# A change to a kernel

A Trainium2 kernel in raw Bass. Each change is traced through the code before it is run; then its result is given, and at the end why.

## The inputs

The reference program's inputs, by name, type and shape:

~~~text
L0_attn_x: float32 [16, 1024, 256]
L0_attn_W_omega: float32 [256, 256]
L0_attn_b_omega: float32 [256]
L0_attn_log_scale: float32 [256]
L0_attn_ln_gamma: float32 [1024]
L0_attn_ln_beta: float32 [1024]
L0_attn_W1: float32 [512, 1024]
L0_attn_b1: float32 [512]
L0_attn_W2: float32 [256, 512]
L0_attn_b2: float32 [256]
L0_ffn_W1: float32 [1024, 256]
L0_ffn_b1: float32 [1024]
L0_ffn_W2: float32 [256, 1024]
L0_ffn_b2: float32 [256]
~~~

## The kernel

This version passes the check below. Parts that the changes do not touch are left out, as marked.

~~~python
from contextlib import ExitStack
import concourse.bass as bass
from concourse import mybir
ALU = mybir.AluOpType
ACT = mybir.ActivationFunctionType
AX = mybir.AxisListType
F32 = mybir.dt.float32
F16 = mybir.dt.float16
BF16 = mybir.dt.bfloat16
U32 = mybir.dt.uint32
ABSMAX = bass.bass_isa.ReduceOp.absmax
P = 128
# ... lines 13 to 20 left out
def phase_mixer_layer(nc, x, w_omega, b_omega, log_scale, ln_gamma, ln_beta, w1, b1, w2, b2,
                      f_w1, f_b1, f_w2, f_b2, pos_table, out):
    BATCH, SEQ, D = x.shape
    E1, C = w1.shape
    F = f_w1.shape[0]
    CH = 512
    NT = CH // P
    CHUNKS = BATCH * SEQ // CH
    KD, KC, KE, KF = D // P, C // P, E1 // P, F // P
    PER_SEQ = SEQ // CH
    assert PER_SEQ == 2 and KD == 2 and C == 4 * D and KE == 4 and KF == 8
    SLOTS = 4
    LAG = 3
# ... lines 34 to 36 left out
    with ctx:
        def sb(name, shape, dt=F32):
            return ctx.enter_context(nc.sbuf_tensor(name, shape, dt))
        def sem(name):
            return ctx.enter_context(nc.semaphore(name))
# ... lines 42 to 46 left out
        wo_hi = sb("wo_hi", [P, KD, D], F16)
        wo_lo = sb("wo_lo", [P, KD, D], F16)
        w1_hi = sb("w1_hi", [P, KC, E1], F16)
        w1_lo = sb("w1_lo", [P, KC, E1], F16)
        w2_hi = sb("w2_hi", [P, KE, D], F16)
        w2_lo = sb("w2_lo", [P, KE, D], F16)
        fw1_t = sb("fw1_t", [P, KD, F], F16)
        fw2_t = sb("fw2_t", [P, KF, D], F16)
# ... lines 55 to 66 left out
        fb1 = sb("fb1", [P, KF])
        relu_bias = sb("relu_bias", [P, KF])
# ... lines 69 to 107 left out
        turned1 = sb("turned1", [P, 2, KD, CH], F16)
# ... lines 109 to 118 left out
        mr_carry = sb("mr_carry", [P, KD, 1])
        mi_carry = sb("mi_carry", [P, KD, 1])
        rr = sb("rr", [P, KD, CH])
        ri = sb("ri", [P, KD, CH])
        qa = sb("qa", [P, KD, CH])
        qb = sb("qb", [P, KD, CH])
        xs = qb[:, :, :].rearrange("p k n -> p (k n)").rearrange("p (t d) -> p t d", d=D)
        sqr = sb("sqr", [P, KD, CH])
        rb = sb("rb", [P, CH])
        q_hi = sqr[:, 1, 0:CH // 2].bitcast(F16)
        q_lo = sqr[:, 1, CH // 2:CH].bitcast(F16)
        ones_h = sb("ones_h", [P, P], F16)
        turned2 = sb("turned2", [P, 2, KD, CH], F16)
        h2, l2 = turned2[:, 0], turned2[:, 1]
        rows1 = xs2[:, :, :].bitcast(F16).rearrange("p t (i d) -> p t i d", i=2)
        rows2 = sb("rows2", [P, NT, 2, D], F16)
        ident_h = rows2[:, 0, 0, 0:P]
        minus_ident_h = rows2[:, 0, 0, P:2 * P]
        minus_down = rows2[:, 0, 1].bitcast(BF16).rearrange("p (i q) -> p i q", q=P)
        KB = 256
        arena = sb("arena", [P, 64 * KB])
        ch = arena[:, 0:16 * KB].bitcast(F16).rearrange("p (b k n) -> p b k n", b=2, k=KC)
        cl = arena[:, 16 * KB:32 * KB].bitcast(F16).rearrange("p (b k n) -> p b k n", b=2, k=KC)
        z = arena[:, 32 * KB:40 * KB].rearrange("p (k n) -> p k n", k=KE)
        gh = arena[:, 40 * KB:44 * KB].bitcast(F16).rearrange("p (k n) -> p k n", k=KE)
        gl = arena[:, 44 * KB:48 * KB].bitcast(F16).rearrange("p (k n) -> p k n", k=KE)
        rf = arena[:, 48 * KB:56 * KB].rearrange("p (k n) -> p k n", k=SLOTS)
        rh = arena[:, 56 * KB:60 * KB].bitcast(F16).rearrange("p (k n) -> p k n", k=SLOTS)
        rl = arena[:, 60 * KB:64 * KB].bitcast(F16).rearrange("p (k n) -> p k n", k=SLOTS)
        w1_in = arena[:, 32 * KB:48 * KB].rearrange("p (m c) -> p m c", m=KE)
        w1_halves = [arena[:, 8 * KB:16 * KB].rearrange("p (m c) -> p m c", m=KE // 2),
                     x1[:, :, :, :].rearrange("p b t d -> p (b t d)").rearrange("p (m c) -> p m c", m=KE // 2)]
        w1_gamma = [w1_halves[m // 2][:, m % 2] for m in range(KE)]
        gamma_rows = arena[:, 16 * KB:20 * KB]
        beta_rows = arena[:, 20 * KB:24 * KB]
        w_tmp = arena[:, 24 * KB:28 * KB]
        fw2_in = arena[:, 48 * KB:56 * KB].rearrange("p (m f) -> p m f", m=KD)
        fw1_in = arena[:, 56 * KB:64 * KB].rearrange("p (m d) -> p m d", m=KF)
        fw1_signs = x1[:, :, :, :].rearrange("p b t d -> p (b t d)").bitcast(F16)\
            .rearrange("p (s m d) -> p s m d", s=2, m=KF)
        fw2_signs = arena[:, 56 * KB:64 * KB].bitcast(F16).rearrange("p (s m f) -> p s m f", s=2, m=KD)
# ... lines 160 to 162 left out
        ps = ctx.enter_context(nc.psum_tensor("ps", [P, 8, CH], F32))
        ps_rows_a = ps[:, 0:2, :].rearrange("p b (t d) -> p (b t) d", d=D)
# ... lines 165 to 176 left out
        p_fw2 = sem("p_fw2")
# ... lines 178 to 199 left out
        p_tern = sem("p_tern")
# ... lines 201 to 203 left out
        p_plain = sem("p_plain")
# ... lines 205 to 223 left out
        rr_done, ri_done = sem("rr_done"), sem("ri_done")
        ch_done = [sem(f"ch_done{i}") for i in range(4)]
        cl_done = [sem(f"cl_done{i}") for i in range(4)]
# ... lines 227 to 234 left out
        gh_done = [sem(f"gh_done{m}") for m in range(KE)]
        gl_done = [sem(f"gl_done{m}") for m in range(KE)]
        w2_done, x1_done = sem("w2_done"), sem("x1_done")
        bn2_done, mv2_done, ve2_done = sem("bn2_done"), sem("mv2_done"), sem("ve2_done")
        rs2_done, xs2_done = sem("rs2_done"), sem("xs2_done")
        h2_done, l2_done = sem("h2_done"), sem("l2_done")
        turn2_begun, turned2_done = sem("turn2_begun"), sem("turned2_done")
        h1_done, l1_done = sem("h1_done"), sem("l1_done")
        turn1_begun, turned1_done = sem("turn1_begun"), sem("turned1_done")
        f1_done = sem("f1_done")
        relu_done = sem("relu_done")
        rh_done = sem("rh_done")
# ... lines 247 to 252 stand in the diff
                if not isinstance(even, int):
                    for plus in range(7):
                        self.value(1, plus)
                    for plus in (0, 16, 32, 48):
                        self.value(8, plus)
            def value(self, times, plus):
                if isinstance(self.even, int):
                    return times * self.even + plus
                if (times, plus) not in self.held:
                    self.held[times, plus] = self.eng.snap(self.eng.to_reg(self.even * times + plus))
                return self.held[times, plus]
        class Step:
# ... lines 265 to 269 left out
        class Chunk:
            def __init__(self, counts, more):
                self.counts, self.more = counts, more
                self.index = counts.even + more
                self.b = more % 2
            def exists(self):
                return not isinstance(self.index, int) or 0 <= self.index < CHUNKS
# ... lines 277 to 279 left out
        def need(eng, s, c, back=0):
            wait(eng, s, c.counts.value(1, c.more + 1 - back))
        def need_dma(eng, pair, c, back=0):
            wait(eng, pair[c.b], c.counts.value(8, 8 * (c.more - c.b - back) + 16))
        def need_sum(eng, s, c, back=0):
            wait(eng, s, c.counts.value(16, 16 * (c.more + 1 - back)))
        def mixer_rows(c):
            if c.index == 0:
                return ps_rows_first
            return ps_rows_last if c.index == CHUNKS - 1 else ps_rows_b
        def need_turned1(eng, index):
            wait(eng, turned1_done, 16 * NT * (index - 1))
        def need_turned(eng, c, back=0):
            wait(eng, turned2_done, c.counts.value(16 * NT, 16 * NT * (c.more + 1 - back)))
        def need_block(eng, s, m, c, back=0):
            wait(eng, s, c.counts.value(KF, KF * (c.more - back) + m + 1))
# ... lines 296 to 310 left out
        FIRST_SIGNS = 1 + KC + KE // 2
        for k in range(KD):
            for half in range(2):
                groups.append(([(fw1_signs, 4 * half + m, k) for m in range(4)],
                               fw1_t[:, k, 512 * half:512 * half + 512], None, None))
        for k in range(0, KF, 2):
            groups.append(([(fw2_signs, m, k + i) for i in range(2) for m in range(KD)],
                           fw2_t[:, k:k + 2, :].rearrange("p k e -> p (k e)"), None, None))
        SIGN_GROUPS = range(FIRST_SIGNS, len(groups))
        FW1_TURNED = FIRST_SIGNS + 2 * KD
        group_banks = [0] + [(1, 4, 5, 6, 0)[n % 5] for n in range(KC)] + [0, 1]
        group_banks += [n % 2 for n in range(len(SIGN_GROUPS))]
        def group_out(eng, n):
# ... lines 324 to 327 left out
            else:
                eng.wait_ge(p_plain, n - FIRST_SIGNS + 1)
# ... lines 330 to 338 left out
        def _(sp):
# ... lines 340 to 347 left out
            sp.dma_start(fw2_in, f_w2.rearrange("(m p) f -> p m f", p=P)).then_inc(p_fw2, 16)
# ... lines 349 to 351 left out
            def step(s):
                if (c := s.chunk(0)) and c.index < CHUNKS - 1:
                    need(sp, h2_done, c)
                    need(sp, l2_done, c)
                    need_block(sp, f1_done, KF - 1, c, 1)
                    sp.sem_inc(turn2_begun, 1)
                    for j in range(NT):
                        sp.dma_start(turned2[:, :, :, j * P:(j + 1) * P].rearrange("p i k n -> p (i k) n"),
                                     rows2[:, j].rearrange("p i d -> p (i d)"), transpose=True).then_inc(turned2_done, 16)
                if (c := s.chunk(3)) and c.index >= 2:
# ... lines 362 to 368 left out
                if c := s.chunk(4):
                    need(sp, scaled_done, c, 2)
                    sp.dma_start(x_rows[:, c.b], x_v[c.index]).then_inc(x_loaded[c.b], 16)
                if (c := s.chunk(0)) and c.index < CHUNKS - 1:
                    need_dma(sp, x1_biased, c)
                    sp.dma_start(out_v[c.index], x1[:, c.b]).then_inc(stored[c.b], 16)
            run(sp, step, -2)
            last = Chunk(Counts(sp, CHUNKS - 2), 1)
            for half in range(2):
                need(sp, out_done, last, 0 if half == 0 else -1)
                sp.dma_start(out_v[last.index][:, 2 * half:2 * half + 2],
                             x1[:, last.b, 2 * half:2 * half + 2]).then_inc(stored[last.b], 16)
# ... lines 381 to 385 left out
        def _(pool):
# ... lines 387 to 397 left out
            def retrieve(c):
# ... lines 399 to 403 left out
                pool.dma_start(ri[:, :, :], qb[:, :, :], accum_op=ALU.add).then_inc(ri_done, 16)
# ... lines 405 to 410 left out
            def output_sum(c):
                need(pool, out_done, c)
                pool.dma_start(out_v[c.index], x1[:, c.b], accum_op=ALU.add).then_inc(added[c.b], 16)
            def inverse_std_2(c):
                need(pool, ve2_done, c)
                pool.tensor_tensor(rs2[:, :], ve2[:, :], minus_half[:, :], ALU.pow).then_inc(rs2_done, 1)
            def inverse_std_context(c):
                need(pool, cve_done, c)
                need(pool, spread_done, c, 1)
                pool.tensor_tensor(crs[:, :], cve[:, :], minus_half[:, :], ALU.pow).then_inc(crs_done, 1)
            def step(s):
                before, now, nxt, ahead, far = s.chunk(-1), s.chunk(0), s.chunk(1), s.chunk(2), s.chunk(3)
                if nxt and not now:
                    square_lo(nxt, ahead)
                if ahead:
# ... lines 426 to 431 stand in the diff
                    inverse_std_1(far)
                if now:
# ... lines 434 to 447 stand in the diff
                need_sum(pool, q2_done, c)
                need(pool, cl_done[3], c)
                pool.tensor_tensor(sqr[:, 0], sqr[:, 0], sqr[:, 1], ALU.add).then_inc(q_done, 1)
            def square_lo(c, after):
                if after:
                    need(pool, frac_done, after)
                need(pool, q_done, c)
                need(pool, qh_done, c)
                pool.tensor_tensor(q_lo, sqr[:, 0], q_hi, ALU.subtract).then_inc(ql_done, 1)
            def product_imag_sin(c):
                need(pool, mi_done, c)
                need(pool, sin_done, c)
                need(pool, sumr_done, c)
                need_sum(pool, rr_done, c, 1)
                pool.tensor_tensor(qa[:, :, :], mi[:, :, :], sn[:, :, :], ALU.mult).then_inc(qa_done, 1)
            first, second = first_chunks(pool)
# ... lines 464 to 468 left out
            inverse_std_1(second)
# ... lines 470 to 476 left out
        def _(act):
# ... lines 478 to 491 left out
            def normalise_1(c):
                need(act, t1_done, c, 1) if c.index < 3 else need(act, l1_done, c, 3)
                need(act, lean1_done, c)
                if c.index > 1:
                    need_sum(act, ri_done, c, 2)
# ... lines 497 to 500 left out
            def normalise_2(c):
                need(act, h2_done, c, 1)
                need(act, l2_done, c, 1)
                need_turned1(act, min(c.index + 2, CHUNKS - 1))
# ... lines 505 to 509 left out
            def whole_turns(c):
                need(act, y_done, c)
                need_sum(act, q2_done, c, 1)
                act.activation(turn[:, :, :], ph[:, :, :], ACT.Identity, bias=rounder[:, 0:1]).then_inc(turn_done, 1)
            def output(c):
                need_block(act, f2_done, KF - 1, c)
                need(act, xs2_done, c)
                need_dma(act, stored, c)
                act.activation(x1[:, c.b], ps_rows_a, ACT.Copy, scale=down[:, 4:5]).then_inc(out_done, 1)
            def sine(c):
                need(act, frac_done, c)
                need_sum(act, ri_done, c, 1)
# ... lines 522 to 530 left out
            def context_hi(c, part, src):
                need(act, w1_done[KE - 1], c, 2)
                act.copy(ch[:, c.b, 2 * part:2 * part + 2], src).then_inc(ch_done[part], 1)
# ... lines 534 to 538 left out
            def retrieved_real_hi(c):
                need_sum(act, rr_done, c)
                context_hi(c, 2, rr[:, :, :])
            def retrieved_imag_hi(c):
                need_sum(act, ri_done, c)
                context_hi(c, 3, ri[:, :, :])
# ... lines 545 to 571 left out
            def second_hi(c):
                need(act, xs2_done, c)
                need_turned(act, c, 1)
                act.copy(rows2[:, :, 0], xs2[:, :, :]).then_inc(h2_done, 1)
# ... lines 576 to 583 left out
            def relu(c, m):
                need_block(act, f1_done, m, c)
                if m >= SLOTS:
                    need_block(act, rl_done, m - SLOTS, c)
                else:
                    need_block(act, rl_done, m + SLOTS, c, 1)
                act.activation(rf[:, m % SLOTS], ps[:, 4 + m % KE], ACT.Relu, scale=relu_scale[:, 0:1],
                               bias=relu_bias[:, m:m + 1]).then_inc(relu_done, 1)
            def relu_hi(c, m):
                need_block(act, relu_done, m, c)
                if m >= SLOTS:
                    need_block(act, f2_done, m - SLOTS, c)
                else:
                    need_block(act, f2_done, m + SLOTS, c, 1)
                act.copy(rh[:, m % SLOTS], rf[:, m % SLOTS]).then_inc(rh_done, 1)
            def last_mixer(before, now, last):
                sums_hi(last)
                output(before)
# ... lines 602 to 610 left out
                for m in range(KF):
                    if m == KF - 2:
                        normalise_2(last)
                    relu(now, m)
                    relu_hi(now, m)
                act.wait_ge(t1_done, 3)
                need_block(act, f1_done, KF - 1, now)
                act.copy(h2, ps[:, 2:4]).then_inc(h2_done, 1)
            def step(s):
                before, now, nxt, ahead, far = s.chunk(-1), s.chunk(0), s.chunk(1), s.chunk(2), s.chunk(3)
                if now and not ahead:
                    if nxt:
                        last_mixer(before, now, nxt)
                    else:
                        output(before)
                        for m in range(KF):
                            relu(now, m)
                            relu_hi(now, m)
# ... lines 629 to 638 left out
                if before:
                    output(before)
# ... lines 641 to 644 left out
                    normalise_2(now)
                if ahead:
                    cosine(ahead)
                if nxt and not now:
                    for n in W2_GROUPS:
                        group_hi(n)
                    for n in W2_GROUPS:
                        group_lo(n)
                if now:
                    second_hi(now)
                if far:
                    normalise_1(far)
                if ahead:
# ... lines 658 to 673 stand in the diff
                    for n in SIGN_GROUPS[:4]:
# ... lines 675 to 685 stand in the diff
                if now:
                    relu_hi(now, 2)
                    relu(now, 3)
                    relu_hi(now, 3)
                    relu(now, 4)
                if nxt and now:
                    gelu(nxt, 3)
                    gelu_hi(nxt, 3)
                if now:
                    relu(now, 5)
                    relu_hi(now, 4)
                if ahead:
                    square_imag(ahead)
                if now:
                    relu(now, 6)
                if ahead:
                    retrieved_real_hi(ahead)
                if now:
                    relu_hi(now, 5)
                    relu_hi(now, 6)
                if ahead:
                    retrieved_imag_hi(ahead)
# ... lines 708 to 716 stand in the diff
                tiles, hi, lo, scale = groups[n]
                act.wait_ge(p_turned, n + 1)
                if lo is None:
                    act.copy(hi, ps[:, group_banks[n], :]).then_inc(p_plain, 1)
                else:
                    act.activation(hi, ps[:, group_banks[n], :], ACT.Copy,
                                   scale=up[:, scale:scale + 1]).then_inc(p_hi, 1)
            def group_lo(n):
                tiles, hi, lo, scale = groups[n]
                act.wait_ge(p_less, n)
                act.activation(lo, ps[:, group_banks[n], :], ACT.Copy,
                               scale=up[:, scale:scale + 1]).then_inc(p_lo, 1)
            def row_square(m):
# ... lines 730 to 734 left out
            first, second = first_chunks(act)
# ... lines 736 to 738 left out
            group_hi(0)
# ... lines 740 to 751 left out
            for i, (s, w) in enumerate(((p_fw1, fw1_in), (p_fw2, fw2_in))):
# ... lines 753 to 760 left out
            group_hi(1)
# ... lines 762 to 764 left out
            normalise_1(second)
            for n in range(2, 6):
                group_hi(n)
# ... lines 768 to 770 left out
            first_turned(second)
            first_hi(second)
            for n in range(6, 1 + KC):
                group_hi(n)
# ... lines 775 to 784 left out
        def _(pe):
# ... lines 786 to 793 left out
            def omega(c):
                if c.index < 2:
                    need(pe, xh_done, c)
                    need(pe, xl_done, c)
                else:
                    need_turned1(pe, c.index)
# ... lines 800 to 807 left out
            def context_stats(c, after):
                for part in range(4):
                    need(pe, ch_done[part], c)
                    need(pe, cl_done[part], c)
# ... lines 812 to 820 left out
                for j in range(NT):
                    for src in (q_hi, q_lo):
                        last = pe.matmul(ps[:, 3, NT + j:NT + j + 1], src[:, j * P:(j + 1) * P], ones_h[:, 0:1],
                                         start=(src is q_hi), stop=(src is q_lo))
                last.then_inc(stats_done, 1)
            def spread(c):
                need(pe, crs_done, c)
                for j in range(NT):
                    last = pe.transpose(ps[:, 2, j * P:(j + 1) * P], crs[:, j:j + 1].to_broadcast([P, P]), ident[:, :])
                last.then_inc(spread_done, 1)
            def hidden(c, m):
                if c.index == 1:
                    need(pe, z_done[m], c, 1)
                    if m >= 2:
                        need(pe, x1_done, c, 1)
                elif m < 2:
# ... lines 837 to 848 stand in the diff
            def ffn_in(c, m, after):
                if m == 0 and c.index < CHUNKS - 1:
                    need_turned(pe, c)
                elif m == 0:
                    need(pe, h2_done, c)
# ... lines 854 to 860 stand in the diff
                    need(pe, z_done[m], after)
                else:
                    need_block(pe, relu_done, m + KE, c, 1)
                passes = [(a, k) for k in range(KD) for a in (h2, l2)]
                for i, (a, k) in enumerate(passes):
                    last = pe.matmul(ps[:, 4 + m % KE], fw1_t[:, k, m * P:(m + 1) * P], a[:, k],
                                     start=(i == 0), stop=(i == len(passes) - 1))
                last.then_inc(f1_done, 1)
# ... lines 869 to 882 stand in the diff
                    need_block(pe, relu_done, KE + 1, before)
                if not before:
                    pe.wait_ge(p_lo, W2_GROUPS[-1])
                for m in range(KE):
                    need(pe, gh_done[m], c)
                    need(pe, gl_done[m], c)
                if c.index == CHUNKS - 1:
                    need(pe, rbs_done, c)
                    need(pe, csq_done, c)
                rows = mixer_rows(c)
                for j in range(NT):
                    passes = [(a, w, m) for m in range(KE) for a, w in ((gh, w2_hi), (gh, w2_lo), (gl, w2_hi))]
                    for i, (a, w, m) in enumerate(passes):
                        last = pe.matmul(rows[:, j], a[:, m, j * P:(j + 1) * P], w[:, m],
                                         start=(i == 0), stop=(i == len(passes) - 1))
                last.then_inc(w2_done, 1)
# ... lines 899 to 905 left out
            def step(s):
                now, nxt, ahead, far = s.chunk(0), s.chunk(1), s.chunk(2), s.chunk(3)
                if nxt:
                    hidden(nxt, 0)
                    if not now:
                        for n in W2_GROUPS:
                            turn_group(n)
                    hidden(nxt, 1)
                    context_stats(nxt, ahead)
                    if not now:
                        for n in W2_GROUPS:
                            less_hi(n)
                if nxt:
                    hidden(nxt, 2)
# ... lines 920 to 936 stand in the diff
                        ffn_in(now, m, nxt)
                        if nxt and m == KE - 1:
# ... lines 939 to 948 stand in the diff
                        ffn_in(now, m, nxt)
                    if m == 5 and far:
                        omega(far)
                    if now and m >= LAG:
                        ffn_out(now, m - LAG)
                if nxt:
                    mixer_out(nxt, now)
                if now:
                    for m in range(KF - LAG, KF):
                        ffn_out(now, m)
            def bank_free(n):
                used = [i for i in range(n) if group_banks[i] == group_banks[n]]
                if used:
                    group_out(pe, used[-1])
            def turn_group(n):
# ... lines 964 to 971 left out
                for q, (src, m, k) in enumerate(tiles):
                    to, tile = ps[:, group_banks[n], q * P:(q + 1) * P], src[:, m, k * P:(k + 1) * P]
                    if scale in (1, 2):
                        last = pe.matmul(to, tile, ident[:, :], start=(q == 0), stop=False, skip_group_check=True)
# ... lines 976 to 978 left out
            def turn_signs(n):
                tiles = groups[n][0]
                pe.wait_ge(p_tern, 2 if n < FW1_TURNED else 4)
                bank_free(n)
                for q, (src, m, k) in enumerate(tiles):
                    to = ps[:, group_banks[n], q * P:(q + 1) * P]
                    pe.matmul(to, src[:, 0, m, k * P:(k + 1) * P], ident_h, start=True, stop=False)
                    last = pe.matmul(to, src[:, 1, m, k * P:(k + 1) * P], minus_ident_h, start=False, stop=True)
                last.then_inc(p_turned, 1)
            def less_hi(n):
                tiles, hi, lo, scale = groups[n]
                pe.wait_ge(p_hi, n + 1)
                pe.matmul(ps[:, group_banks[n], :], minus_down[:, scale - 1], hi, start=False, stop=True,
                          skip_group_check=True).then_inc(p_less, 1)
# ... lines 993 to 998 left out
            first, second = first_chunks(pe)
# ... lines 1000 to 1010 left out
            first_transposes(second)
# ... lines 1012 to 1021 left out
            omega(second)
# ... lines 1023 to 1025 left out
        def _(dve):
# ... lines 1027 to 1078 left out
            def first_join(c):
                need_turned1(dve, c.index)
# ... lines 1081 to 1083 left out
            def phase_turns(c):
                need(dve, omega_done, c)
                need(dve, abs_done, c, 1)
                need(dve, sin_done, c, 1)
                table = pos_rsqrt[:, c.b * CH:(c.b + 1) * CH]
                for k in range(KD):
                    last = dve.scalar_tensor_tensor(out=ph[:, k], in0=ps[:, 2 + k], scalar=om_bias[:, k:k + 1],
                                                    in1=table, op0=ALU.add, op1=ALU.mult)
                last.then_inc(u_done, 1)
            def phase_sums(c):
                need(dve, u_done, c)
                if c.b:
                    need(dve, ycarry_done, c)
                for k in range(KD):
                    last = dve.tensor_tensor_scan(ph[:, k], ones[:, 0:1].to_broadcast([P, CH]), ph[:, k],
                                                  ph_carry[:, k] if c.b else 0.0, ALU.mult, ALU.add)
                last.then_inc(y_done, 1)
            def carry_phase(c):
                if not c.b:
                    need(dve, y_done, c)
                    dve.tensor_copy(ph_carry[:, :, :], ph[:, :, CH - 1:CH]).then_inc(ycarry_done, 2)
# ... lines 1105 to 1110 left out
            def modulate_real(c):
                need(dve, xf_done, c)
                need(dve, cos_done, c)
                need(dve, ch_done[0], c, 1)
                dve.tensor_tensor(cmr[:, :, :], xf[:, :, :], cs[:, :, :], ALU.mult).then_inc(cmr_done, 1)
            def modulate_imag(c):
                need(dve, xf_done, c)
                need(dve, sin_done, c)
                need(dve, ch_done[1], c, 1)
# ... lines 1120 to 1157 left out
            def product_real_sin(c):
                need(dve, mr_done, c)
                need(dve, sin_done, c)
                need_sum(dve, ri_done, c, 1)
                if c.index:
                    dve.wait_ge(l1_done, min(c.index, CHUNKS - 2))
# ... lines 1164 to 1167 left out
            def retrieve_real_cos(c):
                need(dve, mr_done, c)
                need(dve, ch_done[2], c, 1)
                dve.tensor_tensor(rr[:, :, :], mr[:, :, :], cs[:, :, :], ALU.mult).then_inc(ra_done, 1)
            def retrieve_imag_cos(c):
                need(dve, mi_done, c)
                need(dve, ch_done[3], c, 1)
                dve.tensor_tensor(ri[:, :, :], mi[:, :, :], cs[:, :, :], ALU.mult).then_inc(rb_done, 1)
            def context_lo(c, part, src):
                need(dve, ch_done[part], c)
                need(dve, w1_done[KE - 1], c, 2)
                dve.tensor_tensor(cl[:, c.b, 2 * part:2 * part + 2], src, ch[:, c.b, 2 * part:2 * part + 2],
                                  ALU.subtract).then_inc(cl_done[part], 1)
# ... lines 1181 to 1225 left out
                need(dve, rs2_done, c, 1)
                dve.tensor_scalar(ve2[:, :], mv2[:, :, 1], EPS, LN_SCALE ** -2, ALU.add, ALU.mult)\
                   .then_inc(ve2_done, 1)
            def second_lo(c):
                need(dve, h2_done, c)
                need_turned(dve, c, 1)
                dve.tensor_tensor(rows2[:, :, 1], xs2[:, :, :], rows2[:, :, 0], ALU.subtract).then_inc(l2_done, 1)
            def relu_lo(c, m):
                need_block(dve, rh_done, m, c)
                if m >= SLOTS:
                    need_block(dve, f2_done, m - SLOTS, c)
                else:
                    need_block(dve, f2_done, m + SLOTS, c, 1)
# ... lines 1239 to 1247 stand in the diff
            def last_mixer(now, last):
                lean_2(now)
                second_lo(now)
                context_variance(last)
                for m in range(KE):
                    scale_hidden(last, m)
                for m in range(KE):
                    gelu_lo(last, m)
                for m in range(KF):
                    if m == 3:
                        mixer_residual(last)
                        statistics_2(last)
                        spread_2(last)
                    if m == 5:
                        lean_2(last)
                    relu_lo(now, m)
                need(dve, h2_done, last)
                dve.tensor_tensor(l2, ps[:, 2:4], h2, ALU.subtract).then_inc(l2_done, 1)
            def step(s):
                now, nxt, ahead, far = s.chunk(0), s.chunk(1), s.chunk(2), s.chunk(3)
                if now and not ahead:
                    if nxt:
                        last_mixer(now, nxt)
                    else:
                        for m in range(KF):
                            relu_lo(now, m)
                        output(now)
                    return
                if ahead:
                    fraction(ahead)
                if far:
                    statistics_1(far)
                if now:
                    lean_2(now)
# ... lines 1282 to 1287 stand in the diff
                if far:
                    gains_1(far)
                if ahead:
                    modulate_real(ahead)
                    carry_imag(ahead)
                if nxt:
                    context_variance(nxt)
                if now:
                    second_lo(now)
                if ahead:
                    memory_imag(ahead)
                    sums_real(ahead)
                if far:
                    unit_squares(far)
# ... lines 1302 to 1307 left out
                if far:
                    first_rows_lo(far)
                if ahead:
                    memory_real(ahead)
                    retrieve_imag_cos(ahead)
                if nxt:
                    scale_hidden(nxt, 3)
                if now:
                    relu_lo(now, 0)
                if ahead:
                    retrieve_real_cos(ahead)
                if now:
                    relu_lo(now, 1)
                if ahead:
                    product_real_sin(ahead)
# ... lines 1323 to 1331 stand in the diff
                    gelu_lo(nxt, 0)
                if now:
                    relu_lo(now, 2)
                if far:
                    first_join(far)
                if nxt and now:
                    gelu_lo(nxt, 1)
                if now:
# ... lines 1340 to 1351 stand in the diff
                if now:
                    relu_lo(now, 5)
                    relu_lo(now, 6)
                if ahead:
                    context_lo(ahead, 3, ri[:, :, :])
                if now:
                    relu_lo(now, 7)
                if nxt and not now:
# ... lines 1360 to 1365 stand in the diff
                if nxt:
                    statistics_2(nxt)
                    spread_2(nxt)
            def powers(cols):
                link(dve.tensor_scalar(pw[:, cols], pw[:, cols], 1e-30, None, ALU.max))
                link(dve.tensor_scalar(pw[:, cols].bitcast(U32), pw[:, cols].bitcast(U32), EXPONENT_BITS, None,
                                       ALU.bitwise_and))
                link(dve.reciprocal(up[:, cols], pw[:, cols]))
                link(dve.tensor_scalar(up[:, cols], up[:, cols], 2.0 ** 14, None, ALU.mult))
                return dve.tensor_scalar(down[:, cols], pw[:, cols], 2.0 ** -14, None, ALU.mult)
            def signs(i, w, into):
                flat = w.rearrange("p m d -> p (m d)")
                over, under = (into[:, s].rearrange("p m d -> p (m d)") for s in range(2))
                dve.tensor_scalar(over, flat, thr[:, i:i + 1], None, ALU.is_gt).then_inc(p_tern, 1)
                dve.tensor_scalar(under, flat, neg_thr[:, i:i + 1], None, ALU.is_lt).then_inc(p_tern, 1)
            first, second = first_chunks(dve)
# ... lines 1382 to 1396 left out
            dve.tensor_copy(ident_h, ident[:, :])
            link(dve.tensor_scalar(minus_ident_h, ident[:, :], -1.0, None, ALU.mult))
# ... lines 1399 to 1422 left out
            phase_turns(first)
            dve.wait_ge(p_spread, 2)
            dve.tensor_reduce(mags_all[:, 1:2], ps[:, 7, 0:P], AX.X, ALU.max).then_inc(p_root, 1)
            phase_sums(first)
            carry_phase(first)
# ... lines 1428 to 1431 left out
            statistics_1(second)
# ... lines 1433 to 1443 left out
            gains_1(second)
            unit_squares(second)
# ... lines 1446 to 1448 left out
            sums_real(first)
            carry_imag(first)
            carry_real(first)
            dve.wait_ge(p_tab, 16)
            memory_imag(first)
            memory_real(first)
            need(dve, mi_done, first)
            need(dve, sin_done, first)
            dve.tensor_tensor(qa[:, :, :], mi[:, :, :], sn[:, :, :], ALU.mult).then_inc(qa_done, 1)
            retrieve_real_cos(first)
            retrieve_imag_cos(first)
            product_real_sin(first)
            context_lo(first, 0, cmr[:, :, :])
# ... lines 1462 to 1471 stand in the diff
                                          in1=pw[:, 3:4], op0=ALU.mult, op1=ALU.add))
            link(dve.tensor_scalar(pw[:, 4:5], pw[:, 4:5], float(D), None, ALU.add))
            link(powers(slice(2, 5)))
            dve.tensor_scalar(minus_down[:, 1], ident[:, :], down[:, 2:3], -1.0, ALU.mult, ALU.mult).then_inc(p_diag, 1)
            dve.tensor_tensor(h_down[:, :], down[:, 2:3], down[:, 3:4], ALU.mult)
            dve.tensor_scalar(z_down[:, :], down[:, 1:2], 1.0 / RSTD_SCALE, None, ALU.mult)
            dve.tensor_scalar(relu_scale[:, :], up[:, 4:5], 1.0 / LN_SCALE, None, ALU.mult)
            dve.tensor_scalar(relu_bias[:, :], fb1[:, :], up[:, 4:5], None, ALU.mult).then_inc(p_scales, 1)
            dve.wait_ge(p_mean, 1)
# ... lines 1481 to 1486 stand in the diff
        'L0_attn_ln_beta', 'L0_attn_W1', 'L0_attn_b1', 'L0_attn_W2', 'L0_attn_b2',
        'L0_ffn_W1', 'L0_ffn_b1', 'L0_ffn_W2', 'L0_ffn_b2']
def kernel(**inputs):
    import numpy as np
    import concourse.bacc as bacc
    from concourse.bass_utils import run_bass_kernel_spmd
    nc = bacc.Bacc("TRN2", target_bir_lowering=False, num_devices=1)
    arrays, args = {}, []
    for name in _INS:
        a = np.ascontiguousarray(inputs[name])
        arrays[f"in_{name}"] = a
        args.append(nc.dram_tensor(f"in_{name}", a.shape, mybir.dt.from_np(a.dtype), kind="ExternalInput").ap())
# ... lines 1499 to 1507 left out
~~~

## The check

Each version is built for the chip and then run in the instruction-level simulator with its race detector on. The run must end, and the outputs must be finite and agree with the reference within bounds. A version can fail by a data race, a semaphore race, a deadlock, NaN or inf, wrong values, a read of memory that it has not written, or a refusal by the build. The simulator fills memory that was never written with NaN and refuses most reads of bytes that still belong to an earlier tile. The race detector takes semaphore waits and drains, with what follows from them, as order. Queue order serves between TensorE's matmuls and transposes, except in the row-tile case below; on another engine it does not order a compute instruction's write after an earlier compute instruction's read, whatever the distance. It also counts as data races, when nothing orders them, two engines on one PSUM bank and 32-partition quadrant, reads included; two matmuls from different row tiles of one tiling mode into one bank and quadrant; and two Pool instructions in which different Q7 cores both read or both write the same 16 partitions, the cores being counted from each operand's start partition. A wait on an engine's compute instruction covers its earlier compute instructions. Most reads of SBUF or PSUM bytes last written under another tensor's name are refused, padding included.

## Change 1, to the kernel above

~~~diff
--- before.py
+++ after.py
@@ -247,6 +247,7 @@
         rl_done = sem("rl_done")
         f2_done = sem("f2_done")
         out_done = sem("out_done")
+        tile_done = sem("tile_done")
         class Counts:
             def __init__(self, eng, even):
                 self.eng, self.even, self.held = eng, even, {}
@@ -426,6 +427,8 @@
                     base_bias(ahead)
                 if now:
                     inverse_std_2(now)
+                if before:
+                    output_sum(before)
                 if nxt and now:
                     square_lo(nxt, ahead)
                 if far:
@@ -434,14 +437,14 @@
                     x1_bias(now)
                 if nxt:
                     inverse_std_context(nxt)
-                if before:
-                    output_sum(before)
                 if ahead:
                     product_imag_sin(ahead)
                     retrieve(ahead)
                 if ahead:
                     square_sums(ahead)
             def square_sums(c):
+                if c.index == 1:
+                    need_sum(pool, ri_done, c)
                 need(pool, sqr_done, c)
                 need(pool, sqi_done, c)
                 pool.dma_start(sqr[:, :, :], turn[:, :, :], accum_op=ALU.add).then_inc(q2_done, 16)
@@ -658,16 +661,28 @@
                     modulated_hi(ahead)
                 if far:
                     first_rows_hi(far)
+                if now and now.index == 0:
+                    for n in SIGN_GROUPS[4:6]:
+                        group_hi(n)
                 if nxt:
                     spread_out(nxt)
                     gelu(nxt, 0)
                     gelu(nxt, 1)
                     gelu(nxt, 2)
+                if now and now.index == 0:
+                    for n in SIGN_GROUPS[6:]:
+                        group_hi(n)
+                    relu(now, 0)
+                    relu_hi(now, 0)
+                if nxt:
                     gelu_hi(nxt, 0)
                     gelu_hi(nxt, 1)
-                if now:
+                if now and now.index > 0:
                     relu(now, 0)
                     relu_hi(now, 0)
+                if now:
+                    relu(now, 1)
+                    relu_hi(now, 1)
                 if nxt:
                     gelu_hi(nxt, 2)
                 if nxt and not now:
@@ -675,11 +690,7 @@
                         group_hi(n)
                     gelu(nxt, 3)
                     gelu_hi(nxt, 3)
-                    for n in SIGN_GROUPS[4:6]:
-                        group_hi(n)
-                if now:
-                    relu(now, 1)
-                    relu_hi(now, 1)
+                if now:
                     relu(now, 2)
                 if ahead:
                     square_real(ahead)
@@ -708,9 +719,6 @@
                 if now:
                     relu(now, 7)
                     relu_hi(now, 7)
-                if nxt and not now:
-                    for n in SIGN_GROUPS[6:]:
-                        group_hi(n)
                 if far:
                     act.activation(idle_sine[:, :], half_pi[:, 0:1], ACT.Sin)
             def group_hi(n):
@@ -837,12 +845,11 @@
                     need(pe, x1_done, c, 1)
                 else:
                     need_block(pe, relu_done, KF - 4 + m, c, 2)
-                if m == 0:
-                    for part in range(4):
-                        need(pe, ch_done[part], c)
-                        need(pe, cl_done[part], c)
                 passes = [(w, a, k) for k in range(KC) for w, a in ((w1_hi, ch), (w1_hi, cl), (w1_lo, ch))]
                 for i, (w, a, k) in enumerate(passes):
+                    if m == 0 and i % (3 * KD) == 0:
+                        need(pe, ch_done[k // KD], c)
+                        need(pe, cl_done[k // KD], c)
                     last = pe.matmul(ps[:, 4 + m], w[:, k, m * P:(m + 1) * P], a[:, c.b, k],
                                      start=(i == 0), stop=(i == len(passes) - 1))
                 last.then_inc(w1_done[m], 1)
@@ -854,7 +861,7 @@
                     need(pe, l2_done, c)
                 if m == 0:
                     if isinstance(c.index, int) and c.index == 0:
-                        pe.wait_ge(p_plain, len(SIGN_GROUPS))
+                        pe.wait_ge(p_plain, 2 * KD)
                 if m >= KE:
                     need_block(pe, relu_done, m - KE, c)
                 elif after:
@@ -869,14 +876,27 @@
             def ffn_out(c, m):
                 if m == 0:
                     need(pe, out_done, c, 1)
+                    if c.index == 0:
+                        pe.wait_ge(p_plain, len(SIGN_GROUPS))
                 need_block(pe, rh_done, m, c)
                 need_block(pe, rl_done, m, c)
                 for j in range(NT):
-                    for a in (rh, rl):
-                        last = pe.matmul(ps_rows_a[:, j], a[:, m % SLOTS, j * P:(j + 1) * P], fw2_t[:, m],
-                                         start=(m == 0 and j % 2 == 0 and a is rh), stop=(m == KF - 1 and a is rl),
-                                         skip_group_check=True)
+                    last = ffn_tile(m, j)
                 last.then_inc(f2_done, 1)
+            def ffn_tile(m, j):
+                for a in (rh, rl):
+                    last = pe.matmul(ps_rows_a[:, j], a[:, m % SLOTS, j * P:(j + 1) * P], fw2_t[:, m],
+                                     start=(m == 0 and j % 2 == 0 and a is rh), stop=(m == KF - 1 and a is rl),
+                                     skip_group_check=True)
+                return last
+            def last_tiles(c):
+                for m in range(KF - 2, KF):
+                    need_block(pe, rh_done, m, c)
+                    need_block(pe, rl_done, m, c)
+                for j in range(NT):
+                    for m in range(KF - 2, KF):
+                        last = ffn_tile(m, j)
+                    last.then_inc(tile_done, 1)
             def mixer_out(c, before):
                 if before and c.index < CHUNKS - 1:
                     need_block(pe, relu_done, KE, before)
@@ -920,17 +940,19 @@
                     if not now:
                         for n in SIGN_GROUPS[:2]:
                             turn_signs(n)
+                    if now and now.index == 0:
+                        for n in SIGN_GROUPS[4:6]:
+                            turn_signs(n)
                     spread(nxt)
                     hidden(nxt, 3)
+                    if now and now.index == 0:
+                        for n in SIGN_GROUPS[6:]:
+                            turn_signs(n)
                     if not now:
                         for n in SIGN_GROUPS[2:4]:
                             turn_signs(n)
+                        mixer_out(nxt, now)
                         omega(far)
-                        for n in SIGN_GROUPS[4:6]:
-                            turn_signs(n)
-                        mixer_out(nxt, now)
-                        for n in SIGN_GROUPS[6:]:
-                            turn_signs(n)
                         return
                 if now and not ahead:
                     for m in range(KF):
@@ -939,10 +961,12 @@
                             mixer_out(nxt, now)
                         if m >= LAG:
                             ffn_out(now, m - LAG)
-                    for m in range(KF - LAG, KF):
+                    for m in range(KF - LAG, KF if nxt else KF - 2):
                         ffn_out(now, m)
                         if nxt and m == KF - 3:
                             last_transposes(nxt)
+                    if not nxt:
+                        last_tiles(now)
                     return
                 for m in range(KF):
                     if now:
@@ -1239,9 +1263,9 @@
                 dve.tensor_tensor(rl[:, m % SLOTS], rf[:, m % SLOTS], rh[:, m % SLOTS], ALU.subtract)\
                    .then_inc(rl_done, 1)
             def output(c):
-                need_block(dve, f2_done, KF - 1, c)
                 need_dma(dve, x1_biased, c)
                 for half in range(2):
+                    dve.wait_ge(tile_done, 2 * half + 2)
                     to = x1[:, c.b, 2 * half:2 * half + 2]
                     dve.scalar_tensor_tensor(out=to, in0=ps_rows_a[:, 2 * half:2 * half + 2], scalar=down[:, 4:5],
                                              in1=to, op0=ALU.mult, op1=ALU.add).then_inc(out_done, 1)
@@ -1282,6 +1306,10 @@
                 if nxt and not now:
                     dve.wait_ge(p_fw1, 16)
                     signs(0, fw1_in, fw1_signs)
+                if now and now.index == 0:
+                    dve.wait_ge(p_fw2, 16)
+                    dve.wait_ge(p_tern, 2)
+                    signs(1, fw2_in, fw2_signs)
                 if ahead:
                     modulate_imag(ahead)
                     sums_imag(ahead)
@@ -1323,9 +1351,6 @@
                 if nxt and not now:
                     for m in range(KE):
                         gelu_lo(nxt, m)
-                    dve.wait_ge(p_fw2, 16)
-                    dve.wait_ge(p_tern, 2)
-                    signs(1, fw2_in, fw2_signs)
                 if ahead:
                     context_lo(ahead, 0, cmr[:, :, :])
                 if nxt and now:
@@ -1340,12 +1365,13 @@
                     relu_lo(now, 3)
                 if nxt and now:
                     gelu_lo(nxt, 2)
+                if now:
+                    relu_lo(now, 4)
+                if nxt and now:
                     gelu_lo(nxt, 3)
-                if now:
-                    relu_lo(now, 4)
                 if ahead:
                     context_lo(ahead, 1, cmi[:, :, :])
-                if far:
+                if far and now:
                     phase_turns(far)
                 if ahead:
                     context_lo(ahead, 2, rr[:, :, :])
@@ -1360,6 +1386,8 @@
                     dve.wait_ge(p_turned, FW1_TURNED)
                 if nxt:
                     mixer_residual(nxt)
+                if far and not now:
+                    phase_turns(far)
                 if far:
                     phase_sums(far)
                     carry_phase(far)
@@ -1462,10 +1490,6 @@
             first_lo(second)
             context_lo(first, 1, cmi[:, :, :])
             context_lo(first, 2, rr[:, :, :])
-            context_lo(first, 3, ri[:, :, :])
-            phase_turns(second)
-            phase_sums(second)
-            carry_phase(second)
             dve.wait_ge(p_spread, 3)
             link(dve.tensor_reduce(pw[:, 2:5], ps[:, 7, 0:3 * P].rearrange("p (i q) -> p i q", q=P), AX.X, ALU.max))
             link(dve.scalar_tensor_tensor(out=pw[:, 3:4], in0=mags_all[:, 1:2], scalar=C ** 0.5,
@@ -1481,6 +1505,10 @@
             link(dve.tensor_scalar(thr[:, :], ps[:, 7, 3 * P:3 * P + 2], 1.0 / (F * D), EPS, ALU.mult, ALU.add))
             link(dve.tensor_scalar(neg_thr[:, :], thr[:, :], -0.5, None, ALU.mult))
             dve.tensor_scalar(thr[:, :], thr[:, :], 0.5, None, ALU.mult).then_inc(p_thr, 1)
+            context_lo(first, 3, ri[:, :, :])
+            phase_turns(second)
+            phase_sums(second)
+            carry_phase(second)
             prepared(dve)
             run(dve, step, -1)
 _INS = ['L0_attn_x', 'L0_attn_W_omega', 'L0_attn_b_omega', 'L0_attn_log_scale', 'L0_attn_ln_gamma',
~~~

### Trace

1. The hunks in order.
 - `tile_done`: a new semaphore.
 - Pool: `output_sum(before)` moves ahead of `square_lo(nxt, ahead)`. `square_sums` gains a `ri_done` wait for chunk 1.
 - ACT: copies for sign groups 4:6 and 6: leave step -1 for step 0, around `spread_out` and the gelus. `relu(now, 0)` and `relu(now, 1)` shift.
 - PE `hidden`: context waits are spread over the passes.
 - `ffn_in`: the `p_plain` wait falls from 8 to `2 * KD`. `ffn_out` waits for all 8 for chunk 0.
 - `ffn_tile` and `last_tiles`: the last two m of the last chunk go tile by tile, PSUM banks 0 and 1.
 - PE step: `turn_signs` for groups 4:6 and 6: move to step 0; `mixer_out` goes before `omega(far)` in step -1.
 - DVE: `output` waits on `tile_done`; `signs(1, ...)` moves to step 0; `gelu_lo(nxt, 3)`, `phase_turns` and the setup calls shift.

2. `output_sum(before)` on Pool. It waits on `out_done` of `before`. ACT increments that in `output(before)`, after `f2_done` of chunk `before`, which PE completed in its previous step. Pool now waits there ahead of `square_lo(nxt, ahead)`. Lines 629 to 638 of the ACT step are left out, so a cycle through them can be neither shown nor excluded. The printed waits of `output` (`f2_done`, `xs2_done`, `stored`) name nothing that Pool produces later in this step.

3. `square_sums`, index 1: it waits for `ri_done` at 32. `retrieve(ahead)` stands before it on Pool and issues that DMA, so the wait can be met.

4. `hidden`, m = 0. `passes` holds 3 entries per k, and `3 * KD` is 6, so waits fall at i = 0, 6, 12, 18, that is k = 0, 2, 4, 6 and parts 0 to 3. Each part covers `ch[:, c.b, 2 * part:2 * part + 2]`, exactly the two k that follow. Closed.

5. `last_tiles`. D = 256 and CH = 512, so rows j = 0, 1 are in bank 0 and j = 2, 3 in bank 1. `tile_done` rises by 1 per j. DVE half 0 waits for 2 and reads bank 0 while PE writes bank 1; half 1 waits for 4. No bank is shared. The loop `range(KF - LAG, KF - 2)` does m = 5, then 6 and 7 follow. Starts occur only at m = 0. `f2_done` stays two short for the last chunk, and the printed waiters on it there are `relu_hi` and `relu_lo` with `m - SLOTS` at most 3. Closed as far as printed.

6. PSUM in step -1. `mixer_out(0)` now precedes `omega(far)`. The definition of `ps_rows_first` is left out, but `hidden` for chunk 1 waits for `x1_done` when m >= 2, which points to banks 6 and 7. `omega` uses 2 and 3, read by `phase_turns` at `ps[:, 2 + k]`. DVE's `phase_turns(far)` has moved after `mixer_residual(nxt)`, in the same order as PE. No crossing wait appears.

7. Sign groups in step 0, the arena side. There are 8 groups: 0 to 3 are fw1, 4 to 7 are fw2. `fw2_in` is 48 to 56 KB units, shared with `rf`; `fw2_signs` is 56 to 64, shared with `rh` and `rl`. Could `relu(0, 0)` overwrite `fw2_in` before `signs(1, ...)` has read it? ACT reaches it only after `group_hi` of groups 6:, which waits `act.wait_ge(p_turned, n + 1)`. PE increments that after `pe.wait_ge(p_tern, ... 4)`, hence after both `signs(1)` instructions, and after reading `fw2_signs`. Closed by that wait.

8. Sign groups in step 0, banks. Groups 4 to 7 use banks 0, 1, 0, 1. `bank_free(6)` waits for ACT's copy of group 4 (`p_plain` 5), and `ffn_out(0, 0)` waits for `p_plain` 8 before starting on banks 0 and 1. ACT copies 4 and 5 before `spread_out`, and 6 and 7 after the gelus; PE turns 4, 5, then `spread`, `hidden(nxt, 3)`, 6, 7. The two orders agree and no cycle shows.

9. Sign groups in step 0, the moving operand. `turn_signs` also reads `ident_h` and `minus_ident_h`. These are views: `ident_h = rows2[:, 0, 0, 0:P]` and `minus_ident_h = rows2[:, 0, 0, P:2 * P]`. Together they are all of `rows2[:, 0, 0]`, D = 256 elements. Who writes `rows2` next? `second_hi(c)`: `act.copy(rows2[:, :, 0], xs2[:, :, :]).then_inc(h2_done, 1)`. Its t = 0 part is exactly those bytes. It is called `if now: second_hi(now)`, first with now = chunk 0, in step 0, the step to which groups 4 to 7 have been moved.

10. Is `second_hi(0)` held behind the PE reads? Its waits are `need(act, xs2_done, c)` and `need_turned(act, c, 1)`, the latter `turned2_done` >= 0 for chunk 0. Neither comes from PE's sign transposes. On ACT it stands before `if far: normalise_1(far)` and before the new `for n in SIGN_GROUPS[4:6]: group_hi(n)`. Formerly every `group_hi` of the sign groups was in step -1, and its `p_turned` wait put ACT's later `second_hi(0)` after all transposes. The move has taken that away; only groups 0 to 3 are still waited for in step -1.

11. Is the order fixed the other way, the copy before PE's groups 4 and 5? PE waits for `p_tern` 4 and `bank_free`, which for groups 4 and 5 needs ACT's copies of groups 2 and 3, made in step -1. `p_tern` 4 comes from DVE's `signs(1, ...)`, which stands before DVE's `second_lo(now)`, the printed DVE waiter on `h2_done` in this step. So no printed wait ties the PE reads of groups 4 and 5 to ACT's write. The Trainium overview page states that engines run in parallel and synchronise only through semaphores, so these accesses are unordered.

12. Groups 6 and 7 fare differently. `bank_free(6)` waits for `group_hi(4)`, which ACT issues after `second_hi(0)`. Those reads come after the overwrite, so `fw2_t` for k = 4 to 7 would be built from rows of `xs2` in place of the identity, and the values would be wrong too.

13. Remaining places. `ffn_in` for chunk 0 needs only `fw1_t`, groups 0 to 3, matching `p_plain` 4. DVE's retained `dve.wait_ge(p_turned, FW1_TURNED)` still guards `x1`, which holds `fw1_signs`, before `mixer_residual`. `minus_down` in `rows2[:, 0, 1]` is read only by `less_hi`, whose groups still end in step -1.

14. Weighing. The fault is the late reading of `ident_h` and `minus_ident_h` in step 0, while ACT's `second_hi(0)` writes `rows2[:, :, 0]`. For groups 4 and 5 the pair is unordered on every schedule, which the race detector should report early in step 0. The wrong `fw2_t` of groups 6 and 7 would show only in the outputs, later. The forecast is a data race between PE and ACT on `rows2`.

Verdict before the run: it fails with a data race (chance of passing: 4 in 100).

### Result

The version failed with a data race.

~~~text
RaceCondition: Single-core race (core 0)
READ(rows2) without proper synchronization with prior op WRITE(rows2) which is Activation instruction #113, but this READ is only synchronized with Activation instructions through #105.
Prior Instruction I-2001 : ACT TensorCopy wait:S[xs2_done]>=1 out=[dt.float16@rows2_set:[[2048, 128], [512, 4], [1, 256]]] in=[dt.float32@xs2_set:[[1024, 128], [1, 1024]]]  update:S[h2_done]++1
Current Instruction I-6747 :  PE Matmult wait:S[p_plain]>=3 out=[dt.float32@ps_set:[[4096, 128], [1, 128]]] in=[dt.float16@rows2_set:[[2048, 128], [1, 128]], dt.float16@arena_set+28672:[[32768, 128], [1, 128]]] start_tensor_calc=True stop_tensor_calc=False tile_size=(128, 128) tile_position=(0, 0) 
~~~

## Trying a fix

Steps 9 to 11 found this: ACT #113 is `second_hi(0)`; the PE read, group 4's first, waits only for `p_plain` 3. The identities need bytes untouched until group 7 is turned; `fw2_t[:, 7]`, overwritten only by group 7's copy, supplies them without new storage.

~~~diff
--- before.py
+++ after.py
@@ -133,6 +133,6 @@
         rows1 = xs2[:, :, :].bitcast(F16).rearrange("p t (i d) -> p t i d", i=2)
         rows2 = sb("rows2", [P, NT, 2, D], F16)
-        ident_h = rows2[:, 0, 0, 0:P]
-        minus_ident_h = rows2[:, 0, 0, P:2 * P]
+        ident_h = fw2_t[:, KF - 1, 0:P]
+        minus_ident_h = fw2_t[:, KF - 1, P:2 * P]
         minus_down = rows2[:, 0, 1].bitcast(BF16).rearrange("p (i q) -> p i q", q=P)
         KB = 256
~~~

Groups 4 to 6 write only k = 0 to 5 of `fw2_t`. Group 7's copy writes k = 6 and 7 after its `p_turned` wait, which covers every sign transpose, and `ffn_out(0, 0)` waits for that copy. No space is added. The risk is a left-out setup line that uses `fw2_t` as scratch, or a second fault among the change's many moves; both seem less likely than a pass. Chance of passing: 77 in 100.

The patched version passed the check.

The pass confirms that identities in `fw2_t[:, KF - 1]` survive until the last sign transpose; the patched version was not run on a chip. It cures the fault and adds no wait. It rests on left-out setup lines not using those bytes; `fw2_t[:, KF - 2]`, filled by the same copy, should serve too on the same condition (not run). "Waits only for `p_plain` 3" is too narrow: `turn_signs` also waits for `p_tern` 4, from DVE.

## Why change 1 failed

The check's rule decides: a read and a write of the same bytes on two engines need an order. The Trainium overview calls unsynchronised concurrent access a real hazard. In the passing kernel the `p_turned` waits of all eight `group_hi` copies in step -1 gave that order. A chip would be harmed: the seventh and eighth groups would multiply by `xs2` rows (not run).

The trace in hindsight. The forecast was right, and steps 9 to 11 decided it. The recount agrees: 256 elements, waits at i = 0, 6, 12, 18, `p_plain` 5 for the seventh group, six `f2_done` counts for the last chunk. The second fault, in step 12, comes from the same storage read after the overwrite; the patched version lacks it, since `second_hi` does not write `fw2_t`. Step 2 left a cycle open over unprinted ACT lines, and step 6 inferred `ps_rows_first`, whose definition is left out. The patched version, which keeps those moves, settles both doubts for the check.

To carry over. When work is moved to a later place, list every constant it reads that is a view of a working buffer, and check that the next write of those bytes is still ordered after the last such read.
